# A change to a kernel

A Trainium2 kernel in raw Bass. Each change is traced through the code before it is run; then its result is given, and at the end why.

## The inputs

The reference program's inputs, by name, type and shape:

~~~text
x: float32 [2, 1024, 256]
ctx_768: float32 [2, 77, 192]
L0_attn_Wq: float32 [256, 256]
L0_attn_Wk: float32 [256, 256]
L0_attn_Wv: float32 [256, 256]
L0_attn_Wo: float32 [256, 256]
L0_attn_pek: float32 [513, 16]
L0_attn_pev: float32 [513, 16]
L0_xattn_Wq: float32 [256, 1024]
L0_xattn_Wk: float32 [192, 1024]
L0_xattn_Wv: float32 [192, 1024]
L0_xattn_Wo: float32 [1024, 256]
L0_xattn_bo: float32 [256]
L0_ffn_wg: float32 [256, 8]
L0_ffn_W: float32 [8, 256, 256]
L0_ffn_b: float32 [8, 256]
~~~

## The kernel

This version passes the check below. Parts that the changes do not touch are left out, as marked.

~~~python
from contextlib import ExitStack
import concourse.bass as bass
from concourse import mybir
F32 = mybir.dt.float32
BF16 = mybir.dt.bfloat16
U32 = mybir.dt.uint32
ALU = mybir.AluOpType
ACT = mybir.ActivationFunctionType
AX = mybir.AxisListType
P = 128
BATCH, SEQ, D = 2, 1024, 256
TOKENS = BATCH * SEQ
TILES = TOKENS // P
TPB = SEQ // P
KC = D // P
HEADS, HD = 16, 16
PAIRS = HEADS // 2
QUADS = HEADS // 4
SCALE = HD ** 0.5
REL = 256
TERMS = 3
Q_SLOTS = (0, 0, 1, 1, 0, 2)
K_SLOTS = (0, 1, 0, 1, 2, 0)
STACK = len(Q_SLOTS) * HD
BAND = 3 * P
ROW = 127 + BAND
XH, XD = 16, 64
INNER = XH * XD
NCTX, DCTX = 77, 192
CTXC = DCTX // 2
XBANKS = ((0, 6), (6, 12), (12, 16))
XK = XH * NCTX
XCH = (XK + P - 1) // P
XTAIL = XK - (XCH - 1) * P
RSTEPS = 10
EXPERTS = 8
CAP = TOKENS // EXPERTS
EPS = 1e-5
BIG = 1e30
GROUPS = 4
GT = TOKENS // GROUPS // P
BANK = 512
def decoder_layer(nc, x, ctxT, wqT, wkT, wvT, woT, pekT, pek0, pev, xwqT, xwk, xwv, xwo, xbo, wg, weT, be,
                  ident, ones, diag, fold, earlier, experts, out):
    nc.disable_value_cache = True
    qparts = nc.dram_tensor("qparts", (TERMS, D, TOKENS), BF16)
    kparts = nc.dram_tensor("kparts", (TERMS, D, TOKENS), BF16)
    pparts = nc.dram_tensor("pparts", (TERMS, HD, REL), BF16)
    pvrows = nc.dram_tensor("pvrows", (ROW + 1, HD), F32)
    rel = nc.dram_tensor("rel", (2 * HEADS, P, ROW), F32)
    gmat = nc.dram_tensor("gmat", (P, KC, BATCH, XK), F32)
    umat = nc.dram_tensor("umat", (BATCH, XK, D), F32)
    ctx = ExitStack()
    with ctx:
        def sb(name, shape, dt, where=ctx):
            return where.enter_context(nc.sbuf_tensor(name, shape, dt))
        def sem(name):
            return ctx.enter_context(nc.semaphore(name))
        ps = ctx.enter_context(nc.psum_tensor("ps", [P, 8, BANK], F32))
        S_BANK, T_BANK, R_BANK, O_BANK = 0, 4, 6, 7
        idf = sb("idf", [P, P], F32)
# ... lines 62 to 85 left out
        brow = sb("brow", [P, P - 1], F32, proj)
        proj.close()
        att = ExitStack()
        q6 = sb("q6", [STACK, HEADS, SEQ], BF16, att)
        k6 = sb("k6", [STACK, HEADS, SEQ], BF16, att)
        p6 = sb("p6", [STACK, REL], BF16, att)
        pvt = sb("pvt", [P, 3, P * HD], F32, att)
        diag_sb = sb("diag_sb", [P, HEADS * 4], F32, att)
# ... lines 94 to 106 left out
        prob = sb("prob", [P, 2, SEQ], F32, att)
        bias = sb("bias", [P, HEADS, BAND], F32, att)
        pT = sb("pT", [P, 2, 4, TPB - 3, P], F32, att)
        bandT = sb("bandT", [P, 3, HEADS, P], F32, att)
        far = sb("far", [P, 2], F32, att)
        low = sb("low", [P, 2], F32, att)
        rsum = sb("rsum", [P, 2, HEADS], F32, att)
        rrec = sb("rrec", [P, HEADS], F32, att)
        picked = sb("picked", [P, HEADS, P // 2], F32, att)
        oTs = sb("oTs", [P, BANK], F32, att)
        zb = sb("zb", [P, BANK], BF16, att)
        att.close()
        late = ExitStack()
# ... lines 120 to 169 left out
        s_v, s_vc = sem("s_v"), sem("s_vc")
        s_pk, s_pkp, s_pkd, s_pv, s_pvd, s_pad = (sem("s_pk"), sem("s_pkp"), sem("s_pkd"), sem("s_pv"),
                                                  sem("s_pvd"), sem("s_pad"))
        s_tab, s_qk = sem("s_tab"), sem("s_qk")
        s_b = [sem(f"s_b{c}") for c in range(QUADS)]
        s_r, s_s, s_far = sem("s_r"), sem("s_s"), sem("s_far")
        s_rc = sem("s_rc")
        s_rw = [sem("s_rw0"), sem("s_rw1")]
        s_min = sem("s_min")
        s_exp = sem("s_exp")
        s_av = sem("s_av")
        s_vb = sem("s_vb")
        s_oc = sem("s_oc")
        s_of = sem("s_of")
        s_o = sem("s_o")
        s_on = sem("s_on")
        s_rr = sem("s_rr")
        s_t = [sem("s_t0"), sem("s_t1")]
        s_tc = [sem("s_tc0"), sem("s_tc1")]
        s_z = sem("s_z")
        s_go = {e: sem(f"s_go_{e}") for e in ("sp", "pool", "dve", "pe")}
# ... lines 191 to 222 left out
        x_v = x.rearrange("(g s p) d -> g p s d", s=GT, p=P)
        def head_no(b, i, h):
            return b * (TPB * HEADS) + i * HEADS + h
        def rel_writes(b, i, c):
            return b * (8 * TPB * QUADS) + (16 * (i * (QUADS // 2) + c // 2))
        def head_uses(i):
            return PAIRS if i < 4 else HEADS
        def uses_before(i):
            return sum(head_uses(j) + 1 for j in range(i))
        def use(b, i, h):
            own = h // 2 if i < 4 else h
            return b * uses_before(TPB) + (GROUPS + uses_before(i) + own + 1)
        def use_values(b, i):
            return b * uses_before(TPB) + (GROUPS + uses_before(i) + head_uses(i) + 1)
        def banks_of(i, h):
            if i < 4:
                return [(h % 2, 0, i + 1)]
            cut = min(i - 2, 4)
            return [(0, 0, cut), (1, cut, i + 1)]
        def transposed(i, h, k0, k1):
            lo = max(0, i - 2)
            places = []
            if k0 < lo:
                places.append((pT[:, (h // 4) % 2, h % 4, k0:min(k1, lo), :], k0, min(k1, lo)))
            if k1 > lo:
                a = max(k0, lo)
                places.append((bandT[:, a + 2 - i:k1 + 2 - i, h, :], a, k1))
            return places
        def ahead(i, h):
            n = i * HEADS + h + 2
            return (n // HEADS, n % HEADS) if n < TPB * HEADS else None
        def score(k, K):
            at = S_BANK + 2 * (k % 2)
            return ps[:, at:at + 2, :].rearrange("p k n -> p (k n)")[:, 0:K]
        MCH = INNER // P
# ... lines 258 to 260 left out
        XKV = len(units)
# ... lines 262 to 265 left out
        XUNITS = len(units)
        CK = BATCH * NCTX
# ... lines 268 to 282 left out
        def _(sp):
# ... lines 284 to 324 left out
            for n, t in enumerate(K_SLOTS):
                sp.dma_start(p6[n * HD:(n + 1) * HD, :], pparts[t]).then_inc(s_tab, 16)
            for blk in range(3):
                sp.dma_start(pvt[:, blk, :], bass.AP(tensor=pvrows, offset=blk * P * HD, ap=[[HD, P], [1, P * HD]])
                             ).then_inc(s_tab, 16)
            sp.dma_start(diag_sb[:, :], diag).then_inc(s_tab, 16)
            sp.dma_start(fold_sb[:, :, :], fold).then_inc(s_tab, 16)
            def write_rel(b, i, c):
                sp.wait_ge(s_rc, b * (TPB * PAIRS) + (2 * (i * QUADS + c) + 3))
                sl = (i % 2) * HEADS + 4 * c
                sp.dma_start(rel.ap()[sl:sl + 4, :, P:P + REL].rearrange("s r u -> r s u"), rel_out[:, c % 2]
                             ).then_inc(s_rw[c % 2], 16)
            def read_bias(b, i, c):
                if i > 0:
                    sp.wait_ge(s_min, head_no(b, i - 1, 4 * c + 3) + 2)
                sp.wait_ge(s_rw[c % 2], rel_writes(b, i, c) + 32)
                sl = (i % 2) * HEADS + 4 * c
                src = bass.AP(tensor=rel, offset=sl * (P * ROW) + 127, ap=[[ROW - 1, P], [P * ROW, 4], [1, BAND]])
                sp.dma_start(bias[:, 4 * c:4 * c + 4, :], src).then_inc(s_b[c], 16)
            with sp.Fori(0, BATCH) as b:
                sp.wait_ge(s_min, b * (TPB * HEADS) + 1)
                for n in range(len(Q_SLOTS)):
                    for dst, src, t in ((q6, qparts, Q_SLOTS[n]), (k6, kparts, K_SLOTS[n])):
                        src_v = src.ap()[t].rearrange("(h d) n -> d h n", d=HD)
                        sp.dma_start(dst[n * HD:(n + 1) * HD, :, :], src_v[:, :, bass.ds(b * SEQ, SEQ)]
                                     ).then_inc(s_qk, 16)
                for i in range(TPB):
                    for c in range(QUADS):
                        write_rel(b, i, c)
                        if i == 0 and c == 1:
                            sp.wait_ge(s_gu, 48)
                        if c > 0:
                            read_bias(b, i, c - 1)
                    read_bias(b, i, QUADS - 1)
                sp.sem_inc(s_go["sp"], 1)
            sp.wait_ge(s_on, TILES + 1)
            sp.dma_start(wo_sb[:, :, :], woT.rearrange("(c p) n -> p c n", p=P)).then_inc(s_wo, 16)
            sp.dma_start(bo[:, :], xbo.broadcast_to([P, D])).then_inc(s_wo, 16)
            for g in range(2):
                sp.dma_start(xr[:, g], x_v[g]).then_inc(s_xr[g], 16)
            sp.dma_start(g_sb[:, :, :, :], gmat.ap()).then_inc(s_g, 16)
            whole = XK // P
            for b in range(BATCH):
# ... lines 368 to 384 left out
                sp.sem_inc(s_go["sp"], 1)
            sp.wait_ge(s_done, 16 * (TILES // 2))
        @block.gpsimd
        def _(pool):
            pool.wait_ge(s_set, 1)
            def deviation(g):
                pool.wait_ge(s_agg, g + 1)
                nc.gpsimd.tensor_scalar(rstd1[:, :], mv1[:, :, 1], EPS, None, ALU.add).then_inc(s_var, 1)
                pool.wait_ge(s_var, g + 1)
                nc.gpsimd.tensor_tensor(rstd1[:, :], rstd1[:, :], half[:, 0:1].broadcast_to([P, GT]), ALU.pow
                                        ).then_inc(s_rstd, 1)
            deviation(0)
            for g in range(GROUPS):
                if g + 1 < GROUPS:
                    deviation(g + 1)
                for j in range(4):
                    u = 4 * g + j
                    pool.wait_ge(s_rest, u + 1)
                    nc.gpsimd.tensor_copy(parts[:, j, 1, :], rest[:, j, :]).then_inc(s_mid, 1)
            pool.wait_ge(s_vc, TILES // 2)
            pool.sem_inc(s_vb, 1)
            pool.wait_ge(s_av, TPB * QUADS + 2)
            nc.gpsimd.tensor_copy(v_b[:, :, :], x1[:, TPB:TILES, :]).then_inc(s_vb, 1)
            pool.wait_ge(s_wo, 32)
            for g in range(GROUPS):
                pool.wait_ge(s_agg2, g + 1)
                nc.gpsimd.tensor_scalar(rstd2[:, g % 2, :], mv2[:, g % 2, :, 1], EPS, None, ALU.add).then_inc(s_var2, 1)
                pool.wait_ge(s_var2, g + 1)
                nc.gpsimd.tensor_tensor(rstd2[:, g % 2, :], rstd2[:, g % 2, :], half[:, 0:1].broadcast_to([P, GT]),
                                        ALU.pow).then_inc(s_rstd2, 1)
                pool.wait_ge(s_h2, g + 1)
                nc.gpsimd.tensor_tensor(x1[:, GT * g:GT * (g + 1), :], x1[:, GT * g:GT * (g + 1), :],
                                        bo[:, :].unsqueeze(1).broadcast_to([P, GT, D]), ALU.add).then_inc(s_x1b, 1)
            for kc in range(KC):
                pool.wait_ge(s_h2tc[kc], GROUPS)
            with pool.Fori(0, TPB) as j:
                for u in range(2):
                    pool.wait_ge(s_s2, j * 6 + (3 * u + 3))
                    nc.gpsimd.tensor_copy(h2s[:, u, :, :], h2T[:, :, bass.ds(j * P + u * SEQ, P)]).then_inc(s_h2s, 1)
            pool.wait_ge(s_mv3, TILES)
            nc.gpsimd.tensor_scalar(rstd3[:, :], mv3[:, :, 1], EPS, None, ALU.add).then_inc(s_var3, 1)
            pool.wait_ge(s_var3, 1)
            nc.gpsimd.tensor_tensor(rstd3[:, :], rstd3[:, :], half[:, 0:1].broadcast_to([P, TILES]), ALU.pow
                                    ).then_inc(s_rstd3, 1)
        LAST_USE = GROUPS + BATCH * uses_before(TPB)
        @block.scalar
        def _(act):
            act.sem_inc(s_rc, 1)
            act.sem_inc(s_exp, 2)
            act.wait_ge(s_cst, 80)
            act.wait_ge(s_pk, 1)
            nc.scalar.copy(pk_parts[:, 0, :], pk_d[:, :]).then_inc(s_pkp, 1)
            act.wait_ge(s_pkp, 2)
            nc.scalar.copy(pk_parts[:, 1, :], pk_r[:, :]).then_inc(s_pkp, 1)
            for g in range(GROUPS):
                act.wait_ge(s_t[1], g + 1)
                if g >= 2:
                    act.wait_ge(s_v, 2 * (g - 1))
                nc.scalar.copy(hT[:, g % 2, 1, :], ps[:, T_BANK + 1, :]).then_inc(s_tc[1], 1)
                for j in range(4):
                    u = 4 * g + j
# ... lines 446 to 457 left out
            def keep_folded(n, dst, src):
                for k in range(2):
                    act.wait_ge(s_xwc[k], (n + 1 - k) // 2)
                act.dma_start(dst, src).then_inc(s_gu, 16)
# ... lines 462 to 473 left out
            def rel_copy(b, i, pair):
                c, pos = pair // 2, pair % 2
                act.wait_ge(s_r, b * (TPB * PAIRS) + (i * PAIRS + pair + 1))
                if pos == 0:
                    act.wait_ge(s_rw[c % 2], rel_writes(b, i, c) + 16)
                nc.scalar.copy(rel_out[:, c % 2, 2 * pos:2 * pos + 2, :].rearrange("p s j -> p (s j)"),
                               ps[:, R_BANK, :]).then_inc(s_rc, 1)
            def softmax(b, i, h):
                act.wait_ge(s_min, head_no(b, i, h) + 2)
                K = (i + 1) * P
                nc.scalar.activation(prob[:, h % 2, 0:K], score(h, K), ACT.Exp, bias=low[:, h % 2:h % 2 + 1],
                                     scale=-1.0, accum_out=rsum[:, i % 2, h:h + 1]).then_inc(s_exp, 1)
            def copy_t(b, i, h):
                for bank, k0, k1 in banks_of(i, h):
                    act.wait_ge(s_t[bank], use(b, i, h))
                    if bank == 1:
                        act.wait_ge(s_av, b * (TPB * QUADS) + (i * QUADS + h // 4 + 1))
                        act.wait_ge(s_t[1], b * uses_before(TPB) + (GROUPS + uses_before(i)))
                        places = transposed(i, h, k0, k1)
                        for to, a, z in places:
                            ins = nc.scalar.copy(to, ps[:, T_BANK + 1, (a - k0) * P:(z - k0) * P].rearrange(
                                "p (k n) -> p k n", n=P))
                        ins.then_inc(s_tc[1], 1)
            def copy_out(b, i):
                act.wait_ge(s_o, b * TPB + (i + 2))
                nc.scalar.copy(oTs[:, :], ps[:, O_BANK, :]).then_inc(s_oc, 1)
            with act.Fori(0, BATCH) as b:
                for pair in range(PAIRS):
                    rel_copy(b, 0, pair)
# ... lines 503 to 505 left out
                for i in range(TPB):
                    for h in range(HEADS):
                        copy_t(b, i, h)
                        if ahead(i, h):
                            softmax(b, *ahead(i, h))
                        if h % 2 == 1 and i + 1 < TPB:
                            rel_copy(b, i + 1, h // 2)
                        if h == 1 and i > 0:
                            copy_out(b, i - 1)
                copy_out(b, TPB - 1)
            act.wait_ge(s_on, TILES + 1)
            for g in range(GROUPS + 1):
                if g < GROUPS:
                    act.wait_ge(s_t[1], LAST_USE + g + 1)
                    if g >= 2:
                        act.wait_ge(s_att, g - 1)
                    nc.scalar.copy(oT[:, g % 2, 1, :], ps[:, T_BANK + 1, :]).then_inc(s_tc[1], 1)
                if g >= 1:
                    act.wait_ge(s_h2t[1], g)
# ... lines 525 to 537 left out
            def cross_step(j, u, following):
                act.wait_ge(s_xt, j * 6 + (3 * u + 9))
                act.wait_ge(s_xu, j * 2 + (u + 1))
                nc.scalar.copy(xpT[:, u, XCH - 2, :], ps[:, 5, 0:P])
                nc.scalar.copy(xpT[0:XTAIL, u, XCH - 1, :], ps[0:XTAIL, 5, P:2 * P]).then_inc(s_xc[2], 1)
                if following is not None:
                    cross_exp(*following)
# ... lines 545 to 552 left out
            def route(j, v):
                act.wait_ge(s3_t, j + 2)
                act.wait_ge(s3_y, j * 8 + 8)
                nc.scalar.copy(h3T[:, v, :], ps[:, 4, :]).then_inc(s3_tc, 1)
                act.wait_ge(s3_r, j * RSTEPS + 2)
                nc.scalar.activation(expb[:, :, :], below[:, :, :], ACT.Exp).then_inc(s3_e, 1)
                act.wait_ge(s3_wt, j + 1)
                nc.scalar.copy(wgtT[:, v, :], ps[0:EXPERTS, 6, 0:2 * P]).then_inc(s3_wc, 1)
            route(0, 0)
            with act.Fori(0, TILES // 4 - 1) as jj:
# ... lines 563 to 566 left out
        def _(dve):
            dve.sem_inc(s_min, 1)
            dve.sem_inc(s_on, 1)
            nc.vector.memset(half[:, :], -0.5).then_inc(s_set, 1)
            nc.vector.memset(zrow[:, :], 0.0)
            nc.vector.memset(brow[:, :], BIG).then_inc(s_set, 1)
            def normalise(g):
# ... lines 574 to 629 left out
            def minimum(b, i, h):
                n = head_no(b, i, h)
                w0 = max(0, i - 2) * P
                K = (i + 1) * P
                dve.wait_ge(s_s, n + 1)
                if h % 4 == 0:
                    dve.wait_ge(s_b[h // 4], b * (16 * TPB) + (16 * i + 16))
                dve.wait_ge(s_exp, n + 1)
                first = BIG
                if i > 2:
                    nc.vector.tensor_reduce(far[:, h % 2:h % 2 + 1], score(h, K)[:, 0:w0], AX.X, ALU.min
                                            ).then_inc(s_far, 1)
                    dve.wait_ge(s_far, b * ((TPB - 3) * HEADS) + ((i - 3) * HEADS + h + 1))
                    first = far[:, h % 2:h % 2 + 1]
                dve.sem_inc(s_go["dve"], 1)
                s = score(h, K)[:, w0:K]
                nc.vector.tensor_tensor_reduce(s, s, bias[:, h, BAND - (K - w0):BAND], 1.0, first,
                                               ALU.add, ALU.min, low[:, h % 2:h % 2 + 1]).then_inc(s_min, 1)
            def copy_t(b, i, h):
                for bank, k0, k1 in banks_of(i, h):
                    if bank == 0:
                        dve.wait_ge(s_t[0], use(b, i, h))
                        dve.wait_ge(s_av, b * (TPB * QUADS) + (i * QUADS + h // 4 + 1))
                        dve.wait_ge(s_t[1], b * uses_before(TPB) + (GROUPS + uses_before(i)))
                        for to, a, z in transposed(i, h, k0, k1):
                            ins = nc.vector.tensor_copy(to, ps[:, T_BANK, (a - k0) * P:(z - k0) * P].rearrange(
                                "p (k n) -> p k n", n=P))
                        ins.then_inc(s_tc[0], 1)
            def pick(b, i):
                for bank in range(2):
                    dve.wait_ge(s_t[bank], use_values(b, i))
                    dve.wait_ge(s_o, b * TPB + (i + 1))
                    nc.vector.tensor_tensor(
                        picked[:, :, 32 * bank:32 * bank + 32].rearrange("p h (g q) -> p g h q", q=4),
                        ps[:, T_BANK + bank, :].rearrange("p (g h q) -> p g h q", g=8, q=4),
                        diag_sb[:, :].rearrange("p (h q) -> p h q", q=4).unsqueeze(1).broadcast_to([P, 8, HEADS, 4]),
                        ALU.mult).then_inc(s_tc[bank], 1)
            def finish(b, i):
                nc.vector.reciprocal(rrec[:, :], rsum[:, i % 2, :]).then_inc(s_rr, 1)
                dve.wait_ge(s_rr, b * TPB + (i + 1))
                dve.wait_ge(s_of, b * TPB + (i + 1))
                nc.vector.tensor_tensor(
                    x1[:, bass.ds(b * TPB + i, 1), :].rearrange("p o (h d) -> p (o h) d", d=HD),
                    ps[:, O_BANK, :].rearrange("p (h r) -> p h r", r=32)[:, :, 0:HD],
                    rrec[:, :].unsqueeze(2).broadcast_to([P, HEADS, HD]), ALU.mult).then_inc(s_on, 1)
            with dve.Fori(0, BATCH) as b:
                minimum(b, 0, 0)
                minimum(b, 0, 1)
                for i in range(TPB):
                    for h in range(HEADS):
                        if ahead(i, h):
                            minimum(b, *ahead(i, h))
                        copy_t(b, i, h)
                        if h == 3 and i > 0:
                            finish(b, i - 1)
                    pick(b, i)
                finish(b, TPB - 1)
            dve.wait_ge(s_on, TILES + 1)
            def copy_o(g):
                dve.wait_ge(s_t[0], LAST_USE + g + 1)
                if g >= 2:
                    dve.wait_ge(s_att, g - 1)
                nc.vector.tensor_copy(oT[:, g % 2, 0, :], ps[:, T_BANK, :]).then_inc(s_tc[0], 1)
            def copy_h2(g):
                dve.wait_ge(s_h2t[0], g + 1)
                nc.vector.tensor_copy(h2T[:, 0, g * BANK:(g + 1) * BANK], ps[:, 0, :]).then_inc(s_h2tc[0], 1)
            copy_o(0)
            for g in range(GROUPS):
# ... lines 698 to 725 left out
            def cross_low(j, u):
                for n, (h0, h1) in enumerate(XBANKS):
                    dve.wait_ge(s_s2, j * 6 + (3 * u + n + 7))
                    nc.vector.tensor_reduce(xlow[:, u, h0:h1],
                                            ps[:, n, 0:(h1 - h0) * NCTX].rearrange("p (h k) -> p h k", k=NCTX),
                                            AX.X, ALU.min).then_inc(s_xl, 1)
            def cross_normalise(j, u):
                for n, (h0, h1) in enumerate(XBANKS):
                    dve.wait_ge(s_xe, j * 6 + (3 * u + n + 4))
                    nc.vector.reciprocal(xrec[:, h0:h1], xsum[:, u, h0:h1]).then_inc(s_xs, 1)
                    dve.wait_ge(s_xs, j * 6 + (3 * u + n + 1))
                    p3 = xp[:, u, h0 * NCTX:h1 * NCTX].rearrange("p (h k) -> p h k", k=NCTX)
                    nc.vector.tensor_tensor(p3, p3, xrec[:, h0:h1].unsqueeze(2).broadcast_to([P, h1 - h0, NCTX]),
                                            ALU.mult).then_inc(s_xn, 1)
# ... lines 740 to 784 left out
                def link(ins):
                    step[0] += 1
                    ins.then_inc(s3_r, 1)
                    dve.wait_ge(s3_r, j * RSTEPS + step[0])
# ... lines 789 to 806 left out
                def link(ins):
                    step[0] += 1
                    ins.then_inc(s3_r, 1)
                    dve.wait_ge(s3_r, j * RSTEPS + step[0])
# ... lines 811 to 821 left out
            def add_bias(j, u):
                dve.wait_ge(s3_b, j + 1)
                xt = x1[:, bass.ds(2 * j + u, 1), :].rearrange("p o d -> p (o d)")
                nc.vector.tensor_tensor(xt, ps[:, 7, u * D:(u + 1) * D], xt, ALU.add).then_inc(s3_acc, 1)
                dve.wait_ge(s3_acc, j * 18 + (9 * u + 10))
# ... lines 827 to 857 left out
        @block.tensor
        def _(pe):
            pe.sem_inc(s_av, 2)
            pe.sem_inc(s_o, 1)
            pe.wait_ge(s_cst, 80)
            pe.wait_ge(s_w, 48)
            def turn_normalised(g):
                pe.wait_ge(s_h, g + 1)
                for kc in range(KC):
                    if g >= 1:
                        pe.wait_ge(s_tc[kc], g)
                    for s in range(GT):
                        mm = pe.transpose(ps[:, T_BANK + kc, s * P:(s + 1) * P], hg[:, s, kc * P:(kc + 1) * P],
                                          idf[:, :])
                    mm.then_inc(s_t[kc], 1)
            turn_normalised(0)
            for g in range(GROUPS):
# ... lines 875 to 927 left out
            for k in range(2):
                pe.wait_ge(s_xwc[k], (XUNITS + 1 - k) // 2)
            pe.wait_ge(s_tab, 16 * 11)
            def rel_scores(b, i, pair):
                pe.wait_ge(s_rc, b * (TPB * PAIRS) + i * PAIRS + pair + 1)
                for s in range(2):
                    mm = pe.matmul(ps[:, R_BANK, s * REL:(s + 1) * REL],
                                   q6[:, bass.ds(2 * pair + s, 1), i * P:(i + 1) * P].rearrange("p o n -> p (o n)"),
                                   p6[:, :], start=True, stop=True)
                mm.then_inc(s_r, 1)
            def scores(b, i, h):
                pe.wait_ge(s_exp, head_no(b, i, h) + 1)
                K = (i + 1) * P
                for n0 in range(0, K, BANK):
                    n1 = min(K, n0 + BANK)
                    mm = pe.matmul(score(h, K)[:, n0:n1], q6[:, h, i * P:(i + 1) * P], k6[:, h, n0:n1],
                                   start=True, stop=True)
                mm.then_inc(s_s, 1)
            def transposes(b, i, h):
                pe.wait_ge(s_exp, head_no(b, i, h) + 3)
                for bank, k0, k1 in banks_of(i, h):
                    pe.wait_ge(s_tc[bank], use(b, i, h) - 1)
                    for kb in range(k0, k1):
                        mm = pe.transpose(ps[:, T_BANK + bank, (kb - k0) * P:(kb - k0 + 1) * P],
                                          prob[:, h % 2, kb * P:(kb + 1) * P], idf[:, :])
                    mm.then_inc(s_t[bank], 1)
            def zero_out(b, i):
                pe.wait_ge(s_on, b * TPB + (i + 1))
                pe.matmul(ps[:, O_BANK, :], zb[:, 0:P], zb[:, :], start=True, stop=False, skip_group_check=True)
            def values(b, i, c, k0, k1):
                for bank in range(2):
                    pe.wait_ge(s_tc[bank], use(b, i, 4 * c + 3))
                for kb in range(k0, k1):
                    for k in range(4):
                        h = 4 * c + k
                        probs = pT[:, c % 2, k, kb, :] if kb < i - 2 else bandT[:, kb + 2 - i, h, :]
                        mm = pe.matmul(ps[32 * k:32 * k + HD, O_BANK, c * P:(c + 1) * P],
                                       v_b[:, kb, h * HD:(h + 1) * HD], probs,
                                       start=False, stop=False, skip_group_check=True)
                if k1 == i + 1:
                    mm.then_inc(s_av, 1)
            def rel_values(b, i):
                first = max(0, 2 - i)
                for bank in range(2):
                    pe.wait_ge(s_tc[bank], use_values(b, i) - 1)
                    for g in range(8):
                        for blk in range(first, 3):
                            for e in range(2):
                                q = 8 * (8 * bank + g) + 4 * e
                                mm = pe.matmul(ps[64 * e:64 * e + 64, T_BANK + bank, g * 64:(g + 1) * 64].rearrange(
                                                   "p (h q) -> p h q", q=4),
                                               pvt[:, blk, (P - 4 - q) * HD:(P - q) * HD], bandT[:, blk, :, q:q + 4],
                                               start=(blk == first), stop=(blk == 2))
                    mm.then_inc(s_t[bank], 1)
            def fold_values(b, i):
                for bank in range(2):
                    pe.wait_ge(s_tc[bank], use_values(b, i))
                for k in range(4):
                    for e in range(2):
                        to = ps[32 * k:32 * k + HD, O_BANK, :].rearrange("p (c g e q) -> p c g e q", c=QUADS, e=2, q=4)
                        mm = pe.matmul(to[:, :, :, e, :], fold_sb[:, e, :],
                                       picked[:, k:HEADS:4, :].rearrange("p c (g q) -> p c g q", q=4),
                                       start=False, stop=True, skip_group_check=True)
                mm.then_inc(s_o, 1)
            def turn_back(b, i):
                pe.wait_ge(s_oc, b * TPB + (i + 1))
                for c in range(QUADS):
                    mm = pe.transpose(ps[:, O_BANK, c * P:(c + 1) * P], oTs[:, c * P:(c + 1) * P], idf[:, :])
                mm.then_inc(s_of, 1)
            with pe.Fori(0, BATCH) as b:
                pe.wait_ge(s_qk, b * (16 * 2 * len(Q_SLOTS)) + 16 * 2 * len(Q_SLOTS))
                pe.wait_ge(s_vb, b + 1)
                pe.sem_inc(s_go["pe"], 1)
                with pe.Fori(0, PAIRS) as pair:
                    rel_scores(b, 0, pair)
                scores(b, 0, 0)
                scores(b, 0, 1)
                pe.wait_ge(s_z, 1)
                for i in range(TPB):
                    for h in range(HEADS):
                        if ahead(i, h):
                            scores(b, *ahead(i, h))
                        transposes(b, i, h)
                        if h % 2 == 1 and i + 1 < TPB:
                            rel_scores(b, i + 1, h // 2)
                        c, k = h // 4, h % 4
                        if c > 0:
                            if h == 4:
                                zero_out(b, i)
                            k0, k1 = (i + 1) * k // 4, (i + 1) * (k + 1) // 4
                            if k1 > k0:
                                values(b, i, c - 1, k0, k1)
                        elif i > 0 and h == 0:
                            fold_values(b, i - 1)
                        elif i > 0 and h == 2:
                            turn_back(b, i - 1)
                    values(b, i, QUADS - 1, 0, i + 1)
                    rel_values(b, i)
                fold_values(b, TPB - 1)
                turn_back(b, TPB - 1)
            pe.wait_ge(s_on, TILES + 1)
            pe.wait_ge(s_wo, 32)
            def turn_o(g):
                for kc in range(KC):
                    pe.wait_ge(s_tc[kc], LAST_USE + g)
                    for s in range(GT):
                        mm = pe.transpose(ps[:, T_BANK + kc, s * P:(s + 1) * P],
                                          x1[:, GT * g + s, kc * P:(kc + 1) * P], idf[:, :])
                    mm.then_inc(s_t[kc], 1)
            def turn_h2(g):
                pe.wait_ge(s_h2, g + 1)
# ... lines 1039 to 1110 left out
            def turn_rows(j, v):
                pe.wait_ge(s3_h, j + 1)
                pe.wait_ge(s3_tc, j + 1)
                for kc in range(KC):
                    for u in range(2):
                        at = (2 * kc + u) * P
                        mm = pe.transpose(ps[:, 4, at:at + P], h3[:, v, u, kc * P:(kc + 1) * P], idf[:, :])
                mm.then_inc(s3_t, 1)
# ... lines 1119 to 1135 left out
            def turn_weights(j, v):
                pe.wait_ge(s3_w, j + 2)
                pe.wait_ge(s3_wc, j + 1)
                for u in range(2):
                    mm = pe.transpose(ps[0:EXPERTS, 6, u * P:(u + 1) * P], wgt[:, v, u, :], idf[:, :])
                mm.then_inc(s3_wt, 1)
            def biases(j, v):
                pe.wait_ge(s3_wc, j + 2)
                pe.wait_ge(s3_acc, j * 18 + 1)
                for u in range(2):
                    mm = pe.matmul(ps[:, 7, u * D:(u + 1) * D], wgtT[:, v, u * P:(u + 1) * P], be_sb[:, :],
                                   start=True, stop=True)
                mm.then_inc(s3_b, 1)
            def experts_out(j, v, u, q):
                pe.wait_ge(s3_acc, j * 18 + (9 * u + 2 * q + 3))
                for kc in range(KC):
                    at = (2 * kc + u) * P
                    mm = pe.matmul(ps[:, q, :], h3T[:, v, at:at + P], we_sb[:, kc, q * BANK:(q + 1) * BANK],
                                   start=(kc == 0), stop=(kc == KC - 1))
                mm.then_inc(s3_y, 1)
# ... lines 1156 to 1181 left out
def kernel(**inputs):
# ... lines 1183 to 1188 left out
    arrays = {
# ... lines 1190 to 1196 left out
        "pek0": _np.tile(a["L0_attn_pek"][0], P // HD).reshape(P, 1),
# ... lines 1198 to 1216 left out
    for name, v in arrays.items():
        v = _np.ascontiguousarray(v)
        ins[f"in_{name}"] = v
        args.append(nc.dram_tensor(f"in_{name}", v.shape, _mybir.dt.from_np(v.dtype), kind="ExternalInput").ap())
    out = nc.dram_tensor("out_0", (TOKENS, D), _mybir.dt.float32, kind="ExternalOutput").ap()
# ... lines 1222 to 1225 left out
~~~

## The check

Each version is built for the chip and then run in the instruction-level simulator with its race detector on. The run must end, and the outputs must be finite and agree with the reference within bounds. A version can fail by a data race, a semaphore race, a deadlock, NaN or inf, wrong values, a read of memory that it has not written, or a refusal by the build. The simulator fills memory that was never written with NaN and refuses most reads of bytes that still belong to an earlier tile. The race detector takes semaphore waits and drains, with what follows from them, as order. Queue order serves between TensorE's matmuls and transposes, except in the row-tile case below; on another engine it does not order a compute instruction's write after an earlier compute instruction's read, whatever the distance. It also counts as data races, when nothing orders them, two engines on one PSUM bank and 32-partition quadrant, reads included; two matmuls from different row tiles of one tiling mode into one bank and quadrant; and two Pool instructions in which different Q7 cores both read or both write the same 16 partitions, the cores being counted from each operand's start partition. A wait on an engine's compute instruction covers its earlier compute instructions. Most reads of SBUF or PSUM bytes last written under another tensor's name are refused, padding included.

## Change 1, to the kernel above

~~~diff
--- before.py
+++ after.py
@@ -86,7 +86,7 @@
         brow = sb("brow", [P, P - 1], F32, proj)
         proj.close()
         att = ExitStack()
-        q6 = sb("q6", [STACK, HEADS, SEQ], BF16, att)
+        q6 = sb("q6", [STACK, 2, HEADS, P], BF16, att)
         k6 = sb("k6", [STACK, HEADS, SEQ], BF16, att)
         p6 = sb("p6", [STACK, REL], BF16, att)
         pvt = sb("pvt", [P, 3, P * HD], F32, att)
@@ -107,13 +107,13 @@
         prob = sb("prob", [P, 2, SEQ], F32, att)
         bias = sb("bias", [P, HEADS, BAND], F32, att)
         pT = sb("pT", [P, 2, 4, TPB - 3, P], F32, att)
-        bandT = sb("bandT", [P, 3, HEADS, P], F32, att)
+        bandT = sb("bandT", [P, 2, 3, HEADS, P], F32, att)
         far = sb("far", [P, 2], F32, att)
         low = sb("low", [P, 2], F32, att)
         rsum = sb("rsum", [P, 2, HEADS], F32, att)
-        rrec = sb("rrec", [P, HEADS], F32, att)
+        rrec = sb("rrec", [P, 2, HEADS], F32, att)
         picked = sb("picked", [P, HEADS, P // 2], F32, att)
-        oTs = sb("oTs", [P, BANK], F32, att)
+        oTs = sb("oTs", [P, 2, BANK], F32, att)
         zb = sb("zb", [P, BANK], BF16, att)
         att.close()
         late = ExitStack()
@@ -170,7 +170,7 @@
         s_v, s_vc = sem("s_v"), sem("s_vc")
         s_pk, s_pkp, s_pkd, s_pv, s_pvd, s_pad = (sem("s_pk"), sem("s_pkp"), sem("s_pkd"), sem("s_pv"),
                                                   sem("s_pvd"), sem("s_pad"))
-        s_tab, s_qk = sem("s_tab"), sem("s_qk")
+        s_tab, s_k, s_q = sem("s_tab"), sem("s_k"), [sem("s_q0"), sem("s_q1")]
         s_b = [sem(f"s_b{c}") for c in range(QUADS)]
         s_r, s_s, s_far = sem("s_r"), sem("s_s"), sem("s_far")
         s_rc = sem("s_rc")
@@ -179,9 +179,12 @@
         s_exp = sem("s_exp")
         s_av = sem("s_av")
         s_vb = sem("s_vb")
+        s_of = sem("s_of")
         s_oc = sem("s_oc")
-        s_of = sem("s_of")
-        s_o = sem("s_o")
+        s_rv = sem("s_rv")
+        s_pick = sem("s_pick")
+        s_fo = sem("s_fo")
+        s_fa = sem("s_fa")
         s_on = sem("s_on")
         s_rr = sem("s_rr")
         s_t = [sem("s_t0"), sem("s_t1")]
@@ -228,12 +231,10 @@
         def head_uses(i):
             return PAIRS if i < 4 else HEADS
         def uses_before(i):
-            return sum(head_uses(j) + 1 for j in range(i))
+            return sum(head_uses(j) for j in range(i))
         def use(b, i, h):
             own = h // 2 if i < 4 else h
             return b * uses_before(TPB) + (GROUPS + uses_before(i) + own + 1)
-        def use_values(b, i):
-            return b * uses_before(TPB) + (GROUPS + uses_before(i) + head_uses(i) + 1)
         def banks_of(i, h):
             if i < 4:
                 return [(h % 2, 0, i + 1)]
@@ -246,8 +247,10 @@
                 places.append((pT[:, (h // 4) % 2, h % 4, k0:min(k1, lo), :], k0, min(k1, lo)))
             if k1 > lo:
                 a = max(k0, lo)
-                places.append((bandT[:, a + 2 - i:k1 + 2 - i, h, :], a, k1))
+                places.append((bandT[:, i % 2, a + 2 - i:k1 + 2 - i, h, :], a, k1))
             return places
+        PAIR_AT = (3, 5, 6, 8, 9, 11, 12, 14)
+        QUARTER_AT = (4, 7, 10, 13)
         def ahead(i, h):
             n = i * HEADS + h + 2
             return (n // HEADS, n % HEADS) if n < TPB * HEADS else None
@@ -329,6 +332,13 @@
                              ).then_inc(s_tab, 16)
             sp.dma_start(diag_sb[:, :], diag).then_inc(s_tab, 16)
             sp.dma_start(fold_sb[:, :, :], fold).then_inc(s_tab, 16)
+            def load_q(b, i):
+                if i > 1:
+                    sp.wait_ge(s_s, head_no(b, i - 2, HEADS - 1) + 1)
+                for n in range(len(Q_SLOTS)):
+                    src_v = qparts.ap()[Q_SLOTS[n]].rearrange("(h d) n -> d h n", d=HD)
+                    sp.dma_start(q6[n * HD:(n + 1) * HD, i % 2, :, :], src_v[:, :, bass.ds(b * SEQ + i * P, P)]
+                                 ).then_inc(s_q[i % 2], 16)
             def write_rel(b, i, c):
                 sp.wait_ge(s_rc, b * (TPB * PAIRS) + (2 * (i * QUADS + c) + 3))
                 sl = (i % 2) * HEADS + 4 * c
@@ -343,11 +353,11 @@
                 sp.dma_start(bias[:, 4 * c:4 * c + 4, :], src).then_inc(s_b[c], 16)
             with sp.Fori(0, BATCH) as b:
                 sp.wait_ge(s_min, b * (TPB * HEADS) + 1)
-                for n in range(len(Q_SLOTS)):
-                    for dst, src, t in ((q6, qparts, Q_SLOTS[n]), (k6, kparts, K_SLOTS[n])):
-                        src_v = src.ap()[t].rearrange("(h d) n -> d h n", d=HD)
-                        sp.dma_start(dst[n * HD:(n + 1) * HD, :, :], src_v[:, :, bass.ds(b * SEQ, SEQ)]
-                                     ).then_inc(s_qk, 16)
+                load_q(b, 0)
+                load_q(b, 1)
+                for n in range(len(K_SLOTS)):
+                    src_v = kparts.ap()[K_SLOTS[n]].rearrange("(h d) n -> d h n", d=HD)
+                    sp.dma_start(k6[n * HD:(n + 1) * HD, :, :], src_v[:, :, bass.ds(b * SEQ, SEQ)]).then_inc(s_k, 16)
                 for i in range(TPB):
                     for c in range(QUADS):
                         write_rel(b, i, c)
@@ -355,6 +365,8 @@
                             sp.wait_ge(s_gu, 48)
                         if c > 0:
                             read_bias(b, i, c - 1)
+                    if 0 < i < TPB - 1:
+                        load_q(b, i + 1)
                     read_bias(b, i, QUADS - 1)
                 sp.sem_inc(s_go["sp"], 1)
             sp.wait_ge(s_on, TILES + 1)
@@ -430,6 +442,7 @@
         @block.scalar
         def _(act):
             act.sem_inc(s_rc, 1)
+            act.sem_inc(s_oc, 1)
             act.sem_inc(s_exp, 2)
             act.wait_ge(s_cst, 80)
             act.wait_ge(s_pk, 1)
@@ -488,15 +501,15 @@
                     act.wait_ge(s_t[bank], use(b, i, h))
                     if bank == 1:
                         act.wait_ge(s_av, b * (TPB * QUADS) + (i * QUADS + h // 4 + 1))
-                        act.wait_ge(s_t[1], b * uses_before(TPB) + (GROUPS + uses_before(i)))
+                        act.wait_ge(s_rv, b * (4 * TPB) + (4 * i + 4))
                         places = transposed(i, h, k0, k1)
                         for to, a, z in places:
                             ins = nc.scalar.copy(to, ps[:, T_BANK + 1, (a - k0) * P:(z - k0) * P].rearrange(
                                 "p (k n) -> p k n", n=P))
                         ins.then_inc(s_tc[1], 1)
             def copy_out(b, i):
-                act.wait_ge(s_o, b * TPB + (i + 2))
-                nc.scalar.copy(oTs[:, :], ps[:, O_BANK, :]).then_inc(s_oc, 1)
+                act.wait_ge(s_av, b * (TPB * QUADS) + ((i + 1) * QUADS + 2))
+                nc.scalar.copy(oTs[:, i % 2, :], ps[:, O_BANK, :]).then_inc(s_oc, 1)
             with act.Fori(0, BATCH) as b:
                 for pair in range(PAIRS):
                     rel_copy(b, 0, pair)
@@ -508,9 +521,9 @@
                         copy_t(b, i, h)
                         if ahead(i, h):
                             softmax(b, *ahead(i, h))
-                        if h % 2 == 1 and i + 1 < TPB:
-                            rel_copy(b, i + 1, h // 2)
-                        if h == 1 and i > 0:
+                        if h in PAIR_AT and i + 1 < TPB:
+                            rel_copy(b, i + 1, PAIR_AT.index(h))
+                        if h == 2 and i > 0:
                             copy_out(b, i - 1)
                 copy_out(b, TPB - 1)
             act.wait_ge(s_on, TILES + 1)
@@ -567,6 +580,7 @@
         def _(dve):
             dve.sem_inc(s_min, 1)
             dve.sem_inc(s_on, 1)
+            dve.sem_inc(s_pick, 1)
             nc.vector.memset(half[:, :], -0.5).then_inc(s_set, 1)
             nc.vector.memset(zrow[:, :], 0.0)
             nc.vector.memset(brow[:, :], BIG).then_inc(s_set, 1)
@@ -650,28 +664,33 @@
                     if bank == 0:
                         dve.wait_ge(s_t[0], use(b, i, h))
                         dve.wait_ge(s_av, b * (TPB * QUADS) + (i * QUADS + h // 4 + 1))
-                        dve.wait_ge(s_t[1], b * uses_before(TPB) + (GROUPS + uses_before(i)))
+                        dve.wait_ge(s_rv, b * (4 * TPB) + (4 * i + 4))
                         for to, a, z in transposed(i, h, k0, k1):
                             ins = nc.vector.tensor_copy(to, ps[:, T_BANK, (a - k0) * P:(z - k0) * P].rearrange(
                                 "p (k n) -> p k n", n=P))
                         ins.then_inc(s_tc[0], 1)
-            def pick(b, i):
-                for bank in range(2):
-                    dve.wait_ge(s_t[bank], use_values(b, i))
-                    dve.wait_ge(s_o, b * TPB + (i + 1))
-                    nc.vector.tensor_tensor(
-                        picked[:, :, 32 * bank:32 * bank + 32].rearrange("p h (g q) -> p g h q", q=4),
-                        ps[:, T_BANK + bank, :].rearrange("p (g h q) -> p g h q", g=8, q=4),
-                        diag_sb[:, :].rearrange("p (h q) -> p h q", q=4).unsqueeze(1).broadcast_to([P, 8, HEADS, 4]),
-                        ALU.mult).then_inc(s_tc[bank], 1)
+            def pick(b, i, g):
+                dve.wait_ge(s_rv, b * (4 * TPB) + (4 * i + g + 9))
+                if i > 0:
+                    dve.wait_ge(s_fo, b * TPB + i)
+                nc.vector.tensor_tensor(
+                    picked[:, :, 16 * g:16 * g + 16].rearrange("p h (g q) -> p g h q", q=4),
+                    ps[:, R_BANK, 0:256].rearrange("p (g h q) -> p g h q", g=4, q=4),
+                    diag_sb[:, :].rearrange("p (h q) -> p h q", q=4).unsqueeze(1).broadcast_to([P, 4, HEADS, 4]),
+                    ALU.mult).then_inc(s_pick, 1)
+            def add_folded(b, i):
+                dve.wait_ge(s_fo, b * TPB + (i + 1))
+                dve.wait_ge(s_oc, b * TPB + (i + 2))
+                nc.vector.tensor_tensor(oTs[:, i % 2, :], ps[:, R_BANK, :], oTs[:, i % 2, :], ALU.add).then_inc(s_fa, 1)
+            def invert(b, i):
+                nc.vector.reciprocal(rrec[:, i % 2, :], rsum[:, i % 2, :]).then_inc(s_rr, 1)
             def finish(b, i):
-                nc.vector.reciprocal(rrec[:, :], rsum[:, i % 2, :]).then_inc(s_rr, 1)
                 dve.wait_ge(s_rr, b * TPB + (i + 1))
                 dve.wait_ge(s_of, b * TPB + (i + 1))
                 nc.vector.tensor_tensor(
                     x1[:, bass.ds(b * TPB + i, 1), :].rearrange("p o (h d) -> p (o h) d", d=HD),
-                    ps[:, O_BANK, :].rearrange("p (h r) -> p h r", r=32)[:, :, 0:HD],
-                    rrec[:, :].unsqueeze(2).broadcast_to([P, HEADS, HD]), ALU.mult).then_inc(s_on, 1)
+                    ps[:, R_BANK, :].rearrange("p (h r) -> p h r", r=32)[:, :, 0:HD],
+                    rrec[:, i % 2, :].unsqueeze(2).broadcast_to([P, HEADS, HD]), ALU.mult).then_inc(s_on, 1)
             with dve.Fori(0, BATCH) as b:
                 minimum(b, 0, 0)
                 minimum(b, 0, 1)
@@ -680,9 +699,20 @@
                         if ahead(i, h):
                             minimum(b, *ahead(i, h))
                         copy_t(b, i, h)
-                        if h == 3 and i > 0:
-                            finish(b, i - 1)
-                    pick(b, i)
+                        if h == 0 and i > 1:
+                            add_folded(b, i - 2)
+                        if h == 1 and i > 1:
+                            finish(b, i - 2)
+                        if h == 2 and i > 0:
+                            invert(b, i - 1)
+                        if h in QUARTER_AT and i > 0:
+                            pick(b, i - 1, QUARTER_AT.index(h))
+                add_folded(b, TPB - 2)
+                finish(b, TPB - 2)
+                for g in range(4):
+                    pick(b, TPB - 1, g)
+                invert(b, TPB - 1)
+                add_folded(b, TPB - 1)
                 finish(b, TPB - 1)
             dve.wait_ge(s_on, TILES + 1)
             def copy_o(g):
@@ -858,7 +888,7 @@
         @block.tensor
         def _(pe):
             pe.sem_inc(s_av, 2)
-            pe.sem_inc(s_o, 1)
+            pe.sem_inc(s_rv, 8)
             pe.wait_ge(s_cst, 80)
             pe.wait_ge(s_w, 48)
             def turn_normalised(g):
@@ -929,10 +959,16 @@
                 pe.wait_ge(s_xwc[k], (XUNITS + 1 - k) // 2)
             pe.wait_ge(s_tab, 16 * 11)
             def rel_scores(b, i, pair):
-                pe.wait_ge(s_rc, b * (TPB * PAIRS) + i * PAIRS + pair + 1)
+                if pair == 0:
+                    pe.wait_ge(s_q[i % 2], b * (16 * len(Q_SLOTS) * TPB // 2) + 16 * len(Q_SLOTS) * (i // 2 + 1))
+                pe.wait_ge(s_rc, b * (TPB * PAIRS) + (i * PAIRS + pair + 1))
+                if i >= 2:
+                    done = sum(at < PAIR_AT[pair] for at in QUARTER_AT)
+                    pe.wait_ge(s_pick, b * (4 * TPB) + (4 * (i - 2) + done + 1))
+                if i >= 3 and pair == 0:
+                    pe.wait_ge(s_on, b * TPB + (i - 1))
                 for s in range(2):
-                    mm = pe.matmul(ps[:, R_BANK, s * REL:(s + 1) * REL],
-                                   q6[:, bass.ds(2 * pair + s, 1), i * P:(i + 1) * P].rearrange("p o n -> p (o n)"),
+                    mm = pe.matmul(ps[:, R_BANK, s * REL:(s + 1) * REL], q6[:, i % 2, 2 * pair + s, :],
                                    p6[:, :], start=True, stop=True)
                 mm.then_inc(s_r, 1)
             def scores(b, i, h):
@@ -940,7 +976,7 @@
                 K = (i + 1) * P
                 for n0 in range(0, K, BANK):
                     n1 = min(K, n0 + BANK)
-                    mm = pe.matmul(score(h, K)[:, n0:n1], q6[:, h, i * P:(i + 1) * P], k6[:, h, n0:n1],
+                    mm = pe.matmul(score(h, K)[:, n0:n1], q6[:, i % 2, h, :], k6[:, h, n0:n1],
                                    start=True, stop=True)
                 mm.then_inc(s_s, 1)
             def transposes(b, i, h):
@@ -952,54 +988,61 @@
                                           prob[:, h % 2, kb * P:(kb + 1) * P], idf[:, :])
                     mm.then_inc(s_t[bank], 1)
             def zero_out(b, i):
-                pe.wait_ge(s_on, b * TPB + (i + 1))
+                pe.wait_ge(s_oc, b * TPB + (i + 1))
                 pe.matmul(ps[:, O_BANK, :], zb[:, 0:P], zb[:, :], start=True, stop=False, skip_group_check=True)
             def values(b, i, c, k0, k1):
+                if k0 == k1:
+                    return
                 for bank in range(2):
                     pe.wait_ge(s_tc[bank], use(b, i, 4 * c + 3))
                 for kb in range(k0, k1):
                     for k in range(4):
                         h = 4 * c + k
-                        probs = pT[:, c % 2, k, kb, :] if kb < i - 2 else bandT[:, kb + 2 - i, h, :]
+                        probs = pT[:, c % 2, k, kb, :] if kb < i - 2 else bandT[:, i % 2, kb + 2 - i, h, :]
                         mm = pe.matmul(ps[32 * k:32 * k + HD, O_BANK, c * P:(c + 1) * P],
                                        v_b[:, kb, h * HD:(h + 1) * HD], probs,
                                        start=False, stop=False, skip_group_check=True)
                 if k1 == i + 1:
                     mm.then_inc(s_av, 1)
-            def rel_values(b, i):
+            def rel_values(b, i, g):
                 first = max(0, 2 - i)
-                for bank in range(2):
-                    pe.wait_ge(s_tc[bank], use_values(b, i) - 1)
-                    for g in range(8):
-                        for blk in range(first, 3):
-                            for e in range(2):
-                                q = 8 * (8 * bank + g) + 4 * e
-                                mm = pe.matmul(ps[64 * e:64 * e + 64, T_BANK + bank, g * 64:(g + 1) * 64].rearrange(
-                                                   "p (h q) -> p h q", q=4),
-                                               pvt[:, blk, (P - 4 - q) * HD:(P - q) * HD], bandT[:, blk, :, q:q + 4],
-                                               start=(blk == first), stop=(blk == 2))
-                    mm.then_inc(s_t[bank], 1)
+                pe.wait_ge(s_pick, b * (4 * TPB) + (4 * i + g + 1))
+                if i + 2 < TPB:
+                    done = sum(at < QUARTER_AT[g] for at in PAIR_AT)
+                    pe.wait_ge(s_rc, b * (TPB * PAIRS) + ((i + 2) * PAIRS + done + 1))
+                if i >= 1 and g == 0:
+                    pe.wait_ge(s_on, b * TPB + (i if i + 1 < TPB else i + 1))
+                for a in range(4):
+                    for blk in range(first, 3):
+                        for e in range(2):
+                            q = 8 * (4 * g + a) + 4 * e
+                            mm = pe.matmul(ps[64 * e:64 * e + 64, R_BANK, a * 64:(a + 1) * 64].rearrange(
+                                               "p (h q) -> p h q", q=4),
+                                           pvt[:, blk, (P - 4 - q) * HD:(P - q) * HD], bandT[:, i % 2, blk, :, q:q + 4],
+                                           start=(blk == first), stop=(blk == 2))
+                mm.then_inc(s_rv, 1)
             def fold_values(b, i):
-                for bank in range(2):
-                    pe.wait_ge(s_tc[bank], use_values(b, i))
+                pe.wait_ge(s_pick, b * (4 * TPB) + (4 * i + 5))
+                if i + 2 < TPB:
+                    pe.wait_ge(s_rc, b * (TPB * PAIRS) + ((i + 3) * PAIRS + 1))
                 for k in range(4):
                     for e in range(2):
-                        to = ps[32 * k:32 * k + HD, O_BANK, :].rearrange("p (c g e q) -> p c g e q", c=QUADS, e=2, q=4)
+                        to = ps[32 * k:32 * k + HD, R_BANK, :].rearrange("p (c g e q) -> p c g e q", c=QUADS, e=2, q=4)
                         mm = pe.matmul(to[:, :, :, e, :], fold_sb[:, e, :],
                                        picked[:, k:HEADS:4, :].rearrange("p c (g q) -> p c g q", q=4),
-                                       start=False, stop=True, skip_group_check=True)
-                mm.then_inc(s_o, 1)
+                                       start=True, stop=True)
+                mm.then_inc(s_fo, 1)
             def turn_back(b, i):
-                pe.wait_ge(s_oc, b * TPB + (i + 1))
+                pe.wait_ge(s_fa, b * TPB + (i + 1))
                 for c in range(QUADS):
-                    mm = pe.transpose(ps[:, O_BANK, c * P:(c + 1) * P], oTs[:, c * P:(c + 1) * P], idf[:, :])
+                    mm = pe.transpose(ps[:, R_BANK, c * P:(c + 1) * P], oTs[:, i % 2, c * P:(c + 1) * P], idf[:, :])
                 mm.then_inc(s_of, 1)
             with pe.Fori(0, BATCH) as b:
-                pe.wait_ge(s_qk, b * (16 * 2 * len(Q_SLOTS)) + 16 * 2 * len(Q_SLOTS))
                 pe.wait_ge(s_vb, b + 1)
                 pe.sem_inc(s_go["pe"], 1)
-                with pe.Fori(0, PAIRS) as pair:
+                for pair in range(PAIRS):
                     rel_scores(b, 0, pair)
+                pe.wait_ge(s_k, b * (16 * len(K_SLOTS)) + 16 * len(K_SLOTS))
                 scores(b, 0, 0)
                 scores(b, 0, 1)
                 pe.wait_ge(s_z, 1)
@@ -1008,21 +1051,26 @@
                         if ahead(i, h):
                             scores(b, *ahead(i, h))
                         transposes(b, i, h)
-                        if h % 2 == 1 and i + 1 < TPB:
-                            rel_scores(b, i + 1, h // 2)
+                        if h in PAIR_AT and i + 1 < TPB:
+                            rel_scores(b, i + 1, PAIR_AT.index(h))
+                        if h in QUARTER_AT and i > 0:
+                            rel_values(b, i - 1, QUARTER_AT.index(h))
+                        if h == 0 and i > 1:
+                            fold_values(b, i - 2)
+                        if h == 1 and i > 1:
+                            turn_back(b, i - 2)
                         c, k = h // 4, h % 4
+                        if h in (0, 1) and i > 0:
+                            values(b, i - 1, QUADS - 1, i * h // 2, i * (h + 1) // 2)
                         if c > 0:
                             if h == 4:
                                 zero_out(b, i)
-                            k0, k1 = (i + 1) * k // 4, (i + 1) * (k + 1) // 4
-                            if k1 > k0:
-                                values(b, i, c - 1, k0, k1)
-                        elif i > 0 and h == 0:
-                            fold_values(b, i - 1)
-                        elif i > 0 and h == 2:
-                            turn_back(b, i - 1)
-                    values(b, i, QUADS - 1, 0, i + 1)
-                    rel_values(b, i)
+                            values(b, i, c - 1, (i + 1) * k // 4, (i + 1) * (k + 1) // 4)
+                values(b, TPB - 1, QUADS - 1, 0, TPB)
+                fold_values(b, TPB - 2)
+                turn_back(b, TPB - 2)
+                for g in range(4):
+                    rel_values(b, TPB - 1, g)
                 fold_values(b, TPB - 1)
                 turn_back(b, TPB - 1)
             pe.wait_ge(s_on, TILES + 1)
~~~

### Trace

1. The hunks, in order.
 - q6 becomes [96, 2, 16, 128], bandT gains a slot dimension of 2, and rrec and oTs are doubled.
 - s_qk is split into s_k and s_q[0..1]. s_o is removed. s_rv, s_pick, s_fo and s_fa are added.
 - `uses_before` drops the "+1" per tile and `use_values` goes.
 - `transposed` indexes `bandT[:, i % 2, ...]`. PAIR_AT and QUARTER_AT are new.
 - SP gets `load_q`, with k6 loaded alone.
 - ACT: s_oc is seeded with 1, `copy_t` waits s_rv, `copy_out` waits s_av and writes `oTs[:, i % 2]`, and rel_copy moves to PAIR_AT.
 - DVE: s_pick is seeded with 1, `pick` works in quarters from R_BANK, `add_folded` and `invert` are new, and `finish` reads R_BANK.
 - PE: s_rv is seeded with 8. rel_scores, rel_values, fold_values and turn_back all write R_BANK (bank 6), while `zero_out` and `values` keep O_BANK (bank 7).

2. SBUF size. q6 goes from 32768 to 8192 bytes per partition, bandT grows by 24576, oTs by 2048 and rrec by 64. The net is +2112 bytes. The total cannot be formed from the printed lines.

3. q6 slots. `load_q(b, i)` for i>1 waits `s_s` for scores(i-2, 15), the last reader of that slot; its rel_scores came earlier on PE. rel_scores(i, 0) waits `96*(i//2+1)` on s_q[i%2]: tile 0 needs 96, tile 2 needs 192, tile 7 needs 384 on s_q[1], and batch 1 starts at 384+96=480. Each load is six DMAs of 16, and two loads on one semaphore are separated by the s_s wait. At the batch boundary SP waits `s_min` for all 128 minima, which follow all scores. SP reaches load_q(i+1) after write_rel(i, 3), whose rel_copy ran in tile i-1, so no cycle forms. scores(b,0,0) waits s_k at 96 per batch. Closed.

4. Bank 4/5 counts. `uses_before` gives 8 for tiles 0-3 and 16 for 4-7, 96 per batch, so LAST_USE is 4+192. Head 4c+3 in tile 0 has own=2c+1, so `use` is 4+2c+2, which matches one copy per bank per pair. Only copy_t now increments s_tc in the loop. Closed.

5. bandT and pT reuse. copy_t(i, h) waits `s_rv >= 4i+4`; with seed 8 that is 4(i-1) rel_values, tiles 0..i-2, exactly the last rel readers of slot i%2. The s_av wait, seed 2, needs 4i+h//4-1 values. At h=0 that covers c=0..2 of tile i-1, enough for pT slot 0; at h=4 it covers c=3, which PE issues at h=0 and 1 of tile i. For i=1 the split is 0..0 and 0..1; the first returns early and the second increments. Closed.

6. O_BANK. values(i-1, 3) ends at h=1 of tile i and copy_out(i-1) waits `4i+2`, all values of tile i-1. zero_out(i) at h=4 waits `s_oc >= i+1`, seed 1, so copy_out(i-1) has finished. All values lack start and add onto the zeros. Is it a fault that no stop ever closes the group? The old fold set stop on 16 of every 32 partitions only and copy_out read all 128; `zero_out` and `values` carry `skip_group_check=True`, as the old fold did, and the Trainium skill's PSUM page says setting `last_mm` has no observable effect on hardware. Closed.

7. R_BANK inside a middle tile, i=4. The PE order is fold(2), turn_back(2), rs(5,0), rv(3,0), rs(5,1), rs(5,2), rv(3,1), and so on to rs(5,7).
 - fold(2) waits s_pick 13 (12 picks, tiles 0..2) and s_rc 41 (40 copies, tiles 0..4).
 - add_folded(2) waits s_fo 3 and s_oc 4; turn_back(2) waits s_fa 3.
 - finish(2) waits s_of 3. rs(5,0) waits `s_on >= 4`, three finishes, tiles 0..2.
 - rv(3,0) waits s_pick 13 and s_rc 42, which includes rel_copy(5,0). rs(5,1) waits s_pick 14, pick(3,0).
 Every reader precedes the next writer.

8. Partitions 16..31 of each quadrant in fold's output are stale. add_folded reads all 128, but rel_scores wrote 128x512 under the same `ps`, so the values are initialised; `finish` takes only r 0:16. Fold's eight matmuls each use start=True; the skill says start clears bits, not data, and no partial sum is resumed. Closed.

9. Tile 7 has no rel_scores, and rv(6,0) waits only `s_on >= 6`, tiles 0..4. Can it overwrite turn_back(5) before finish(5) reads it? PE at h=3 runs transposes(7,3), which waits s_tc[0] for copy_t(7,2). DVE issues finish(5) at h=1, before copy_t(7,2), and the wait covers earlier instructions. rv(6,0) at h=4 is therefore after finish(5). Closed.

10. The batch tail. PE: values(7,3), fold(6), turn_back(6), rv(7,0..3), fold(7), turn_back(7). DVE: add_folded(6), finish(6), four picks, invert(7), add_folded(7), finish(7). rv(7,0) waits s_on 8, finish(6). fold(7) waits s_pick 33. turn_back(7) waits s_fa 8. No cycle. The last R_BANK reader of batch 0 is finish(0,7), which waits `s_of >= 8`, set by turn_back(0,7).

11. What does PE do after turn_back(0,7)? It loops to b=1: `pe.wait_ge(s_vb, b + 1)`, then rel_scores(1,0,0), which writes all of `ps[:, R_BANK, 0:256]` and then 256:512. Its waits, traced:
 - s_vb 2 comes from the Pool copy after s_av 34, i.e. after values(0,7,3), before fold(6).
 - s_q[0] 480 comes from SP after s_min 129, minimum(0,7,15), issued by DVE at h=13 of tile 7.
 - s_rc 65 needs the 64 rel_copies of batch 0, the last in ACT's tile 6.
 - `if i >= 2` and `if i >= 3 and pair == 0` are false for i=0, so neither s_pick nor s_on is waited on.
 None follows finish(0,7).

12. Does another path supply the order? zero_out no longer waits s_on. `s_go["pe"]` is an increment, not a wait, and the printed PE loop head has no other wait. The Fori runs on PE alone, and the counters scaled by b show that no reset separates iterations. PE can issue rel_scores(1,0,0) right behind turn_back(0,7), while DVE is only then released by s_of to read the bank. In the old code finish read O_BANK and rel_scores wrote R_BANK, so this pair did not meet.

13. Consequence: a PE write and a DVE read of the same bytes in bank 6, all quadrants, with no ordering edge. The PSUM page says such a TensorE write beside a VectorE read raises `PSUM_COLLISION`. Values could also be spoiled for token tile 7, but the race is present on any schedule.

14. Remaining places. rrec slots: invert(i) against finish(i-2) is ordered through later s_t and s_tc waits. `picked` reuse is held by s_fo, and for tile 0 of batch 1 by s_rv after fold(0,7) on PE. oTs: copy_out(i) follows values(i,3), which PE issues after turn_back(i-2).

15. Weighing: the counts within a batch close, and the batch crossing does not. finish(0,7) against rel_scores(1,0,0) in R_BANK is unordered on every schedule, ahead of any comparison of values. The forecast is a data race.

Verdict before the run: it fails with a data race (chance of passing: 6 in 100).

### Result

The version failed with a data race.

~~~text
PsumBankConflict: PSUM bank conflict (core 0): PE WRITE(ps) and the earlier DVE READ(ps) both use PSUM bank 6, partitions 0-31, and nothing orders them: the earlier instruction is DVE instruction #613 and engine PE is only synchronized with DVE instructions through #612.
Prior Instruction I-9572 : DVE TensorTensor out=[dt.float32@x1_set:R[DVE_tmp_9581][[4096, 128], [1, 256]]] in=[dt.float32@ps_set+3072:[[4096, 128], [32, 16], [1, 16]], dt.float32@rrec_set+16:[[32, 128], [1, 16], [0, 16]]] op=AluOpType.mult  update:S[s_on]++1
Current Instruction I-12241 :  PE Matmult wait:S[s_rc]>=R[PE_tmp_12238] out=[dt.float32@ps_set+3072:[[4096, 128], [1, 256]]] in=[dt.bfloat16@p6_set:[[256, 96], [1, 256]], dt.bfloat16@q6_set:[[4096, 96], [1, 128]]] start_tensor_calc=True stop_tensor_calc=True tile_size=(128, 128) tile_position=(0, 0) 
~~~

## Trying a fix

Steps 11 to 13 found this. DVE #613, reading `ps_set+3072` with `rrec_set+16`, is finish(0,7); PE I-12241, waiting only `s_rc`, is rel_scores(1,0,0). The repair must supply `s_on` at 9; the batch-loop head orders every later bank 6 write as well.

~~~diff
--- before.py
+++ after.py
@@ -1040,4 +1040,5 @@
             with pe.Fori(0, BATCH) as b:
                 pe.wait_ge(s_vb, b + 1)
+                pe.wait_ge(s_on, b * TPB + 1)
                 pe.sem_inc(s_go["pe"], 1)
                 for pair in range(PAIRS):
~~~

The seed satisfies count 1 in batch 0; batch 1 needs 9, the seed plus eight finishes, before PE writes bank 6. finish(0,7) depends only on work PE has already issued, so no cycle forms. The recounted batch 1 waits for `bandT`, `oTs`, `rrec` and `picked` close. What remains is a fault in batch 1 or in the left-out later phases that the first stop hid; that is the smaller weight. Chance of passing: 88 in 100.

The patched version passed the check.

The run confirms that the wait orders the pair and that no further fault shows in the check; the patched version was not run on a chip. It cures the fault. It gives up only PE's running into batch 1 before the last `finish`, which the shared bank forbids anyway. A wait in `rel_scores` for i = 0 would serve as well.

## Why change 1 failed

The rule is the check's and the Trainium skill's PSUM page: two engines on one bank and quadrant must be ordered. In the passing kernel `finish` read O_BANK, and `zero_out` waited `s_on` before writing that bank, so batch 1's first write to that bank could not overtake the read.

That page measures `PSUM_COLLISION` and wrong read data, so a chip is exposed to harm when the two overlap (not run).

The trace in hindsight. Steps 11 and 12 decided it; the message and the patched version's pass agree with them.

Step 9 is false in "rv(6,0) waits only `s_on >= 6`": `rel_values` also waits `s_pick` at 4·6+0+1 = 25, or 24 picks, tiles 0 to 5. Those picks precede `finish(5)`, so the closing through `copy_t(7,2)` and `s_tc[0]` still stands.

Step 2's space total could not be formed; the run got past the build.

To carry over. When a change moves a reader into a PSUM bank that another engine writes inside a loop, trace the last reader of one iteration against the first writer of the next, with every `if i >= ...` guard evaluated at i = 0.
